# A change to a kernel

A Trainium2 kernel in Tile for eight cores. Each change is traced through the code before it is run; then its result is given, and at the end why.

## The reference

~~~python
import numpy as np
import jax
import jax.numpy as jnp
def _softmax(x, axis=-1):
    return jax.nn.softmax(x, axis=axis)
def _gelu(x):
    return jax.nn.gelu(x, approximate=True)
def _silu(x):
    return jax.nn.silu(x)
def _sigmoid(x):
    return jax.nn.sigmoid(x)
def _layernorm(x, axis=-1, eps=1e-5):
    m = jnp.mean(x, axis=axis, keepdims=True)
    v = jnp.var(x, axis=axis, keepdims=True)
    return (x - m) / jnp.sqrt(v + eps)
def _scatter_add(tgt, idx, src, axis=0):
    return tgt.at[idx].add(src)
def _segment_sum(src, seg, n):
    return jax.ops.segment_sum(src, seg, n)
kernel_name = 'mk_conv_seq_d1_conv_nchw128_649724'
def setup_float32(seed: int = 0):
    np.random.seed(seed)
    _w = jnp.asarray
    def _rec_inputs():
        import jax
        import jax.numpy as jnp
        _gk = jax.random.key(0)
        x = -0.0003482 + 1 * jax.random.normal(jax.random.fold_in(_gk, 1), (16, 128, 96, 96), jnp.float32)
        return x
    x = _rec_inputs()
    def _L0_conv_setup():
        import jax, jax.numpy as jnp
        import numpy as np
        from jax import lax
        B, C, H, W = (16, 128, 96, 96)
        HEADS = 8
        HEAD_DIM = C // HEADS
        HID = 4 * C
        EPS = 1e-05
        def _layernorm(x, w, b):
            mu = jnp.mean(x, axis=-1, keepdims=True)
            var = jnp.mean(jnp.square(x - mu), axis=-1, keepdims=True)
            return (x - mu) / jnp.sqrt(var + EPS) * w + b
        def _l2norm(x):
            n = jnp.sqrt(jnp.sum(jnp.square(x), axis=-1, keepdims=True))
            return x / jnp.maximum(n, 1e-12)
        def _attention(xn, wq, wk, wv, wp):
            b, h, w, c = xn.shape
            q = xn @ wq.T
            k = xn @ wk.T
            v = xn @ wv.T
            def split(t):
                return t.reshape(b, h * w, HEADS, HEAD_DIM).transpose(0, 2, 3, 1)
            q, k, v = (split(q), split(k), split(v))
            q = _l2norm(q)
            k = _l2norm(k)
            scale = HEAD_DIM ** (-0.5)
            attn = jnp.einsum('bhcn,bhdn->bhcd', q, k) * scale
            attn = jax.nn.softmax(attn, axis=-1)
            out = jnp.einsum('bhcd,bhdn->bhcn', attn, v)
            out = out.transpose(0, 3, 1, 2).reshape(b, h, w, c)
            return out @ wp.T
        def _ffn(xn_nchw, w_in, w_dw, w_out):
            h1 = jnp.einsum('bchw,oc->bohw', xn_nchw, w_in[:, :, 0, 0])
            h2 = lax.conv_general_dilated(h1, w_dw, window_strides=(1, 1), padding=((1, 1), (1, 1)), dimension_numbers=('NCHW', 'OIHW', 'NCHW'), feature_group_count=HID)
            h3 = jax.nn.gelu(h2, approximate=False)
            return jnp.einsum('bchw,oc->bohw', h3, w_out[:, :, 0, 0])
        key = jax.random.key(0)
        ks = jax.random.split(key, 12)
        def lin(k, o, i):
            return (jax.random.normal(k, (o, i), jnp.float32) / np.sqrt(i)).astype(jnp.float32)
        return {'x': jax.random.normal(ks[0], (B, C, H, W), jnp.float32), 'ln1_w': jnp.ones((C,), jnp.float32), 'ln1_b': jnp.zeros((C,), jnp.float32), 'wq': lin(ks[1], C, C), 'wk': lin(ks[2], C, C), 'wv': lin(ks[3], C, C), 'wp': lin(ks[4], C, C), 'ln2_w': jnp.ones((C,), jnp.float32), 'ln2_b': jnp.zeros((C,), jnp.float32), 'w_in': (jax.random.normal(ks[5], (HID, C, 1, 1), jnp.float32) / np.sqrt(C)).astype(jnp.float32), 'w_dw': (jax.random.normal(ks[6], (HID, 1, 3, 3), jnp.float32) / 3.0).astype(jnp.float32), 'w_out': (jax.random.normal(ks[7], (C, HID, 1, 1), jnp.float32) / np.sqrt(HID)).astype(jnp.float32)}
    _L0_conv_all = _L0_conv_setup()
    _L0_conv_in = {k: v for k, v in _L0_conv_all.items() if k in ('ln1_w', 'ln1_b', 'wq', 'wk', 'wv', 'wp', 'ln2_w', 'ln2_b', 'w_in', 'w_dw', 'w_out', )}
    del _L0_conv_all
    return {
        "x": x,
        "L0_conv_ln1_w": _L0_conv_in["ln1_w"],
        "L0_conv_ln1_b": _L0_conv_in["ln1_b"],
        "L0_conv_wq": _L0_conv_in["wq"],
        "L0_conv_wk": _L0_conv_in["wk"],
        "L0_conv_wv": _L0_conv_in["wv"],
        "L0_conv_wp": _L0_conv_in["wp"],
        "L0_conv_ln2_w": _L0_conv_in["ln2_w"],
        "L0_conv_ln2_b": _L0_conv_in["ln2_b"],
        "L0_conv_w_in": _L0_conv_in["w_in"],
        "L0_conv_w_dw": _L0_conv_in["w_dw"],
        "L0_conv_w_out": _L0_conv_in["w_out"],
    }
def reference_float32(x, L0_conv_ln1_w, L0_conv_ln1_b, L0_conv_wq, L0_conv_wk, L0_conv_wv, L0_conv_wp, L0_conv_ln2_w, L0_conv_ln2_b, L0_conv_w_in, L0_conv_w_dw, L0_conv_w_out):
    import jax
    import jax.numpy as jnp
    def _L0_conv_ref(x, ln1_w, ln1_b, wq, wk, wv, wp, ln2_w, ln2_b, w_in, w_dw, w_out):
        import jax, jax.numpy as jnp
        import numpy as np
        from jax import lax
        B, C, H, W = (16, 128, 96, 96)
        HEADS = 8
        HEAD_DIM = C // HEADS
        HID = 4 * C
        EPS = 1e-05
        def _layernorm(x, w, b):
            mu = jnp.mean(x, axis=-1, keepdims=True)
            var = jnp.mean(jnp.square(x - mu), axis=-1, keepdims=True)
            return (x - mu) / jnp.sqrt(var + EPS) * w + b
        def _l2norm(x):
            n = jnp.sqrt(jnp.sum(jnp.square(x), axis=-1, keepdims=True))
            return x / jnp.maximum(n, 1e-12)
        def _attention(xn, wq, wk, wv, wp):
            b, h, w, c = xn.shape
            q = xn @ wq.T
            k = xn @ wk.T
            v = xn @ wv.T
            def split(t):
                return t.reshape(b, h * w, HEADS, HEAD_DIM).transpose(0, 2, 3, 1)
            q, k, v = (split(q), split(k), split(v))
            q = _l2norm(q)
            k = _l2norm(k)
            scale = HEAD_DIM ** (-0.5)
            attn = jnp.einsum('bhcn,bhdn->bhcd', q, k) * scale
            attn = jax.nn.softmax(attn, axis=-1)
            out = jnp.einsum('bhcd,bhdn->bhcn', attn, v)
            out = out.transpose(0, 3, 1, 2).reshape(b, h, w, c)
            return out @ wp.T
        def _ffn(xn_nchw, w_in, w_dw, w_out):
            h1 = jnp.einsum('bchw,oc->bohw', xn_nchw, w_in[:, :, 0, 0])
            h2 = lax.conv_general_dilated(h1, w_dw, window_strides=(1, 1), padding=((1, 1), (1, 1)), dimension_numbers=('NCHW', 'OIHW', 'NCHW'), feature_group_count=HID)
            h3 = jax.nn.gelu(h2, approximate=False)
            return jnp.einsum('bchw,oc->bohw', h3, w_out[:, :, 0, 0])
        x_hwc = x.transpose(0, 2, 3, 1)
        xn1 = _layernorm(x_hwc, ln1_w, ln1_b)
        attn_out = _attention(xn1, wq, wk, wv, wp)
        x = x + attn_out.transpose(0, 3, 1, 2)
        x_hwc = x.transpose(0, 2, 3, 1)
        xn2 = _layernorm(x_hwc, ln2_w, ln2_b).transpose(0, 3, 1, 2)
        x = x + _ffn(xn2, w_in, w_dw, w_out)
        return x
    def _gn(v, G=32, eps=1e-5):
        B_, C_, H_, W_ = v.shape
        g = v.reshape(B_, G, C_ // G, H_, W_)
        m = jnp.mean(g, axis=(2, 3, 4), keepdims=True)
        s = jnp.var(g, axis=(2, 3, 4), keepdims=True)
        return ((g - m) / jnp.sqrt(s + eps)).reshape(v.shape)
    def _ln_c(v, eps=1e-6):
        m = jnp.mean(v, axis=1, keepdims=True)
        s = jnp.var(v, axis=1, keepdims=True)
        return (v - m) / jnp.sqrt(s + eps)
    def _ln_t(v, eps=1e-5):
        m = jnp.mean(v, axis=-1, keepdims=True)
        s = jnp.var(v, axis=-1, keepdims=True)
        return (v - m) / jnp.sqrt(s + eps)
    def _to_tokens(v):
        B_, C_, H_, W_ = v.shape
        return v.reshape(B_, C_, H_ * W_).transpose(0, 2, 1)
    def _from_tokens(t, like):
        B_, C_, H_, W_ = like.shape
        return t.transpose(0, 2, 1).reshape(B_, C_, H_, W_)
    x = _L0_conv_ref(x, L0_conv_ln1_w, L0_conv_ln1_b, L0_conv_wq, L0_conv_wk, L0_conv_wv, L0_conv_wp, L0_conv_ln2_w, L0_conv_ln2_b, L0_conv_w_in, L0_conv_w_dw, L0_conv_w_out)
    return x
def setup_inputs():
    return {k: jnp.asarray(v).astype(jnp.bfloat16) for k, v in setup_float32(0).items()}
def reference(**inputs):
    out = reference_float32(**{k: v.astype(jnp.float32) for k, v in inputs.items()})
    return jax.tree.map(lambda v: v.astype(jnp.bfloat16), out)
~~~

## The kernel

This version passes the check below. Lines that stand in the diff are not repeated here, as marked.

~~~python
import concourse.bass as bass
import concourse.tile as tile
from concourse import mybir
from concourse.libnrt import PhysicalAddress, logical_to_physical_core_id
from concourse.kernels.custom_comms.operand import get_peer_info
F32 = mybir.dt.float32
BF = mybir.dt.bfloat16
H16 = mybir.dt.float16
I32 = mybir.dt.int32
ALU = mybir.AluOpType
ACTF = mybir.ActivationFunctionType
ENG = mybir.EngineType
AX = mybir.AxisListType
C, H, W = 128, 96, 96
NT = H * W
IMGS = 2
NCH = 6
CR = H // NCH
CT = CR * W
HT = 384
TT = CT // 128
NB = 4
VW = 100
EPS = 1e-5
P = "L0_conv_"
def input_shard_spec():
    return {"x": (("core_a", "core_b", "hbm"), None, None, None)}
def kernel(tc, ins, outs):
    nc = tc.nc
# ... lines 30 to 35 stand in the diff
        const = ctx.enter_context(tc.tile_pool(name="const", bufs=1))
        work = ctx.enter_context(tc.tile_pool(name="work", bufs=2))
        psum = ctx.enter_context(tc.tile_pool(name="psum", bufs=2, space=bass.MemoryType.PSUM))
        def pair(dt=F32):
            w = 512 if dt == F32 else 1024
# ... lines 41 to 47 stand in the diff
            for k in range(NCH):
                SP.dma_start(out=xs[i][:, k * CT:(k + 1) * CT], in_=xi[:, k * CT:(k + 1) * CT])
        def load(name, ap, shape, dt=BF):
            t = const.tile(shape, dt, name=name)
            S.dma_start(out=t[:], in_=ap)
            return t
        wqkv = const.tile([128, 4, 128], BF, name="wqkv")
        for n, key in enumerate(("wq", "wk", "wv", "wp")):
            S.dma_start(out=wqkv[:, n, :], in_=ins[P + key][:, :])
        w_in = load("w_in", ins[P + "w_in"].rearrange("(b o) i p q -> o b (i p q)", b=NB), [128, NB, 128])
        w_dw = load("w_dw", ins[P + "w_dw"].rearrange("(b o) i y z -> o b (i y) z", b=NB), [128, NB, 3, 3])
        w_out = load("w_out", ins[P + "w_out"].rearrange("o i p q -> o (i p q)"), [128, 512])
        lnp_b = const.tile([128, 4], BF, name="lnp_b")
        for n, key in enumerate(("ln1_w", "ln1_b", "ln2_w", "ln2_b")):
            S.dma_start(out=lnp_b[:, n:n + 1], in_=ins[P + key].rearrange("(c o) -> c o", o=1))
        ident = const.tile([128, 128], BF, name="ident")
        identf = const.tile([128, 128], F32, name="identf")
        identh = const.tile([128, 128], H16, name="identh")
        G.memset(identf[:], 0.0)
        G.affine_select(out=identf[:], in_=identf[:], compare_op=ALU.not_equal, fill=1.0, base=0,
                        pattern=[[-1, 128]], channel_multiplier=1)
        cmat = const.tile([128, 128], BF, name="cmat")
        V.tensor_scalar(out=cmat[:], in0=identf[:], scalar1=-1.0 / 128, scalar2=None, op0=ALU.add)
        V.tensor_copy(out=ident[:], in_=identf[:])
        V.tensor_copy(out=identh[:], in_=identf[:])
        onesd = const.tile([128, 1], BF, name="onesd")
        V.memset(onesd[:], 1.0 / 128)
        onesf = const.tile([128, 1], F32, name="onesf")
        V.memset(onesf[:], 1.0)
        nhalf = const.tile([128, TT], F32, name="nhalf")
        G.memset(nhalf[:], -0.5)
        mask = const.tile([128, 8, 16], F32, name="mask")
        G.memset(mask[:], 0.0)
        G.affine_select(out=mask[:], in_=mask[:], compare_op=ALU.is_ge, fill=-1e30, base=0,
                        pattern=[[-16, 8], [0, 16]], channel_multiplier=1)
        G.affine_select(out=mask[:], in_=mask[:], compare_op=ALU.is_ge, fill=-1e30, base=15,
                        pattern=[[16, 8], [0, 16]], channel_multiplier=-1)
# ... lines 85 to 92 stand in the diff
                    o = (2 * p + h) * HT
# ... lines 94 to 100 stand in the diff
            ve = work.tile([128, TT], F32, name="ve", bufs=3)
            V.tensor_scalar(out=ve[:], in0=vp[:, 0:TT], scalar1=EPS, scalar2=None, op0=ALU.add)
            r = work.tile([128, TT], F32, name="r", bufs=3)
            if first:
                S.activation(r[:], ve[:], ACTF.Sqrt)
                V.reciprocal(ve[:], r[:])
                r = ve
            else:
# ... lines 109 to 116 stand in the diff
                    for t in range(3):
                        PE.matmul(ps[:, h, t * 128:(t + 1) * 128], lhsT=R[:, (2 * p + h) * 3 + t, :],
                                  rhs=ident[:], start=True, stop=True)
                sl = slice(2 * p * HT, 2 * (p + 1) * HT)
                V.tensor_tensor(out=dst[:, sl].rearrange("c (h t) -> c h t", h=2),
                                in0=xc[:, sl].rearrange("c (h t) -> c h t", h=2),
                                in1=ps[:, :, 0:HT], op=ALU.mult)
        zb = [const.tile([128, H + 2, W], BF, name=f"z{i}") for i in range(IMGS)]
        for i in range(IMGS):
            G.memset(zb[i][:, 0, :], 0.0)
# ... lines 127 to 149 stand in the diff
        aw = {}
        def attn_weights():
            tp = pair(BF)
            for n in range(4):
                PE.transpose(tp[:, 0, n * 128:(n + 1) * 128], wqkv[:, n, :], ident[:])
            wT = work.tile([128, 2, 128], F32, name="wqkT", tag="pr", bufs=1)
            V.tensor_copy(out=wT[:], in_=tp[:, 0, 0:256].rearrange("p (a b) -> p a b", a=2))
            wpT = const.tile([128, 128], F32, name="wpT")
            V.tensor_copy(out=wpT[:], in_=tp[:, 0, 384:512])
            wvf = const.tile([128, 128], F32, name="wvf")
            V.tensor_copy(out=wvf[:], in_=wqkv[:, 2, :])
            aT = const.tile([128, 256], F32, name="aT")
            V.tensor_scalar(out=aT[:], in0=wT[:].rearrange("p a b -> p (a b)"), scalar1=ln1w, scalar2=None, op0=ALU.mult)
            bp = one()
            PE.matmul(bp[0:1, 0:256], lhsT=ln1b, rhs=wT[:].rearrange("p a b -> p (a b)"), start=True, stop=True)
            brow = const.tile([1, 256], F32, name="brow")
            V.tensor_copy(out=brow[:], in_=bp[0:1, 0:256])
            aw.update(wpT=wpT, wvf=wvf, aT=aT, brow=brow)
        mts = {}
        def attention(i):
            aT, brow, wpT, wvf = (aw[n] for n in ("aT", "brow", "wpT", "wvf"))
            gs = work.tile([128, 129], F32, name="gs", bufs=1)
            V.tensor_copy(out=gs[:], in_=gps[i][:, 0:129])
            ps = one()
# ... lines 174 to 184 stand in the diff
            V.scalar_tensor_tensor(out=qk0[:], in0=brow[:], scalar=float(NT), in1=ps[0:1, 0:256], op0=ALU.mult, op1=ALU.add)
            pr = work.tile([128, 256], F32, name="pr", tag="pr", bufs=1)
# ... lines 187 to 192 stand in the diff
                PE.matmul(ps[:, n:n + 1], lhsT=pr0[:, n * 128:(n + 1) * 128], rhs=onesf[0:1, :], start=False, stop=True)
            n2 = work.tile([128, 2], F32, name="n2", bufs=1)
            V.tensor_scalar(out=n2[:], in0=ps[:, 0:2], scalar1=1e-24, scalar2=None, op0=ALU.max)
            rn = work.tile([128, 2], F32, name="rn", bufs=1)
# ... lines 197 to 207 stand in the diff
            V.scalar_tensor_tensor(out=lg[:], in0=ps[:, 0:128], scalar=rq[:], in1=mask[:].rearrange("p a b -> p (a b)"),
                                   op0=ALU.mult, op1=ALU.add)
            mx = work.tile([128, 1], F32, name="mx", bufs=1)
            V.tensor_reduce(out=mx[:], in_=lg[:], axis=AX.X, op=ALU.max, negate=True)
            ex = work.tile([128, 128], F32, name="ex", bufs=1)
            sm = work.tile([128, 1], F32, name="sm", bufs=1)
            S.activation(ex[:], lg[:], ACTF.Exp, bias=mx[:], accum_out=sm[:])
            rs = work.tile([128, 1], F32, name="rs", bufs=1)
# ... lines 216 to 236 stand in the diff
            wf = const.tile([128, NB, 3, 3], F32, name="wf")
            V.tensor_copy(out=wf[:], in_=w_dw[:])
            u = const.tile([128, NB, 6, 3], F32, name="u")
            g0, g1, g2 = (wf[:, :, n, :] for n in range(3))
            t = const.tile([128, NB, 3], F32, name="ut")
            def ts(o, i0, s):
                V.tensor_scalar(out=o, in0=i0, scalar1=s, scalar2=None, op0=ALU.mult)
            def stt(o, i0, s, i1):
                V.scalar_tensor_tensor(out=o, in0=i0, scalar=s, in1=i1, op0=ALU.mult, op1=ALU.add)
            ts(u[:, :, 0, :], g0, 0.25)
            V.tensor_tensor(out=t[:], in0=g0, in1=g2, op=ALU.add)
            ts(t[:], t[:], -1.0 / 6)
            stt(u[:, :, 1, :], g1, -1.0 / 6, t[:])
            stt(u[:, :, 2, :], g1, 1.0 / 6, t[:])
            t2 = const.tile([128, NB, 3], F32, name="ut2")
            ts(t2[:], g0, 1.0 / 24)
            stt(t2[:], g2, 1.0 / 6, t2[:])
            stt(u[:, :, 3, :], g1, 1.0 / 12, t2[:])
            stt(u[:, :, 4, :], g1, -1.0 / 12, t2[:])
            V.tensor_copy(out=u[:, :, 5, :], in_=g2)
            for b in range(NB):
                wu = work.tile([128, 18, 128], H16, name="wu", tag="h3", bufs=2)
                G.tensor_tensor(out=wu[:], in0=w_in[:, b, :].unsqueeze(1).to_broadcast([128, 18, 128]),
                                in1=u[:, b, :, :].rearrange("p a b -> p (a b)").unsqueeze(2).to_broadcast([128, 18, 128]),
                                op=ALU.mult)
                for g in range(3):
                    ps = pair(H16)
                    for n in range(6):
# ... lines 265 to 278 stand in the diff
                    o = (2 * p + h) * HT
# ... lines 280 to 300 stand in the diff
            Dv = D[:].rearrange("c i t w -> c t i w")
            V.tensor_tensor(out=Dv, in0=z[:, r0 + 2:r0 + 18, :].rearrange("c (t i) w -> c t i w", i=4),
                            in1=z[:, r0:r0 + 16, :].rearrange("c (t i) w -> c t i w", i=4), op=ALU.subtract)
            D4 = work.tile([128, 2, 4, W], H16, name="D4", tag="h768", bufs=2)
            V.tensor_scalar(out=D4[:], in0=D[:, 0:2], scalar1=4.0, scalar2=None, op0=ALU.mult)
            for n, j in enumerate((0, 5)):
                V.tensor_tensor(out=vo(j), in0=D[:, 2 + n], in1=D4[:, n], op=ALU.subtract)
            D2 = work.tile([128, 4, W], H16, name="D2", bufs=1)
            V.tensor_scalar(out=D2[:], in0=D[:, 1], scalar1=2.0, scalar2=None, op0=ALU.mult)
            G.tensor_tensor(out=vo(3), in0=D[:, 2], in1=D2[:], op=ALU.add)
# ... lines 311 to 432 stand in the diff
~~~

## The check

Each version is built for the chip and then run in the instruction-level simulator with its race detector on. The run must end, and the outputs must be finite and agree with the reference within bounds. A version can fail by a data race, a semaphore race, a deadlock, NaN or inf, wrong values, a read of memory that it has not written, or a refusal by the build. The simulator fills memory that was never written with NaN and refuses most reads of bytes that still belong to an earlier tile. Tile gives a tile its slot at its first write; tiles of one tag take their slots in the order in which the code first writes them, while other ready work may be reordered; a deadlock over slots is found when the kernel is built.

## Change 1, to the kernel above

~~~diff
--- before.py
+++ after.py
@@ -30,6 +30,7 @@
     x, out = ins["x"], outs[0]
     V, S, G, PE, SP = nc.vector, nc.scalar, nc.gpsimd, nc.tensor, nc.sync
     NK = IMGS * NCH
+    chunks = [(i, k) for i in range(IMGS) for k in range(NCH)]
     recv = nc.dram_tensor("recv", [NK, 7, 128, CT], BF)
     import contextlib
     with contextlib.ExitStack() as ctx:
@@ -41,7 +42,7 @@
             return psum.tile([128, 2, w], dt, name="pair", tag="pair", bufs=3)
         def one(dt=F32):
             w = 512 if dt == F32 else 1024
-            return psum.tile([128, w], dt, name="one", tag="one", bufs=2)
+            return psum.tile([128, w], dt, name="one", tag="one", bufs=1)
         xs = [const.tile([128, NT], BF, name=f"x{i}") for i in range(IMGS)]
         for i in range(IMGS):
             xi = x[i].rearrange("c h w -> c (h w)")
@@ -85,8 +86,9 @@
         lnp = const.tile([128, 4], F32, name="lnp")
         V.tensor_copy(out=lnp[:], in_=lnp_b[:])
         ln1w, ln1b, ln2w, ln2b = (lnp[:, n:n + 1] for n in range(4))
-        def ln_stats(src, first):
-            xc = work.tile([128, CT], BF, name="xc", bufs=2)
+        st_ = {}
+        def ln_center(key, src, first):
+            xc = work.tile([128, CT], BF, name="xc", bufs=3)
             for p in range(2):
                 ps = pair()
                 for h in range(2):
@@ -94,7 +96,13 @@
                     PE.matmul(ps[:, h, 0:HT], lhsT=cmat[:], rhs=src[:, o:o + HT], start=True, stop=True)
                 S.copy(xc[:, 2 * p * HT:2 * (p + 1) * HT].rearrange("c (h t) -> c h t", h=2), ps[:, :, 0:HT])
             sq = work.tile([128, CT], BF, name="sq", bufs=2)
-            (V if first else G).tensor_tensor(out=sq[:], in0=xc[:], in1=xc[:], op=ALU.mult)
+            if first:
+                V.tensor_tensor(out=sq[:], in0=xc[:], in1=xc[:], op=ALU.mult)
+            else:
+                S.activation(sq[:], xc[:], ACTF.Square)
+            st_[key] = [xc, sq]
+        def ln_rstd(key, first):
+            xc, sq = st_[key]
             vp = one()
             for j in range(TT):
                 PE.matmul(vp[:, j:j + 1], lhsT=sq[:, j * 128:(j + 1) * 128], rhs=onesd[:], start=True, stop=True)
@@ -109,8 +117,9 @@
                 G.tensor_tensor(out=r[:], in0=ve[:], in1=nhalf[:], op=ALU.pow)
             R = work.tile([128, TT, 128], BF, name="R", bufs=2)
             G.tensor_copy(out=R[:], in_=r[:].unsqueeze(2).to_broadcast([128, TT, 128]))
-            return xc, R
-        def ln_apply(xc, R, dst):
+            st_[key] = [xc, R]
+        def ln_apply(key, dst):
+            xc, R = st_.pop(key)
             for p in range(2):
                 ps = pair()
                 for h in range(2):
@@ -127,23 +136,30 @@
             G.memset(zb[i][:, H + 1, :], 0.0)
         def zrows(i, k):
             return zb[i][:, 1 + k * CR:1 + (k + 1) * CR, :].rearrange("c h w -> c (h w)")
+        def xcols(i, k):
+            return xs[i][:, k * CT:(k + 1) * CT]
         XW = 132
-        xTs = [const.tile([128, TT, XW], BF, name=f"xT{n}") for n in range(2)]
-        for t in xTs:
-            G.memset(t[:, :, 128:129], 1.0)
-        gps = {}
-        def p1_chunk(i, k):
-            xc, R = ln_stats(xs[i][:, k * CT:(k + 1) * CT], True)
-            zz = zrows(i, k)
-            ln_apply(xc, R, zz)
+        gps, xTs = {}, {}
+        def p1_a(n):
+            ln_center(n, xcols(*chunks[n]), True)
+        def p1_b(n):
+            ln_rstd(n, True)
+        def p1_c(n):
+            ln_apply(n, zrows(*chunks[n]))
+        def p1_d(n):
+            zz = zrows(*chunks[n])
             ps = pair(BF)
             for j in range(TT):
                 PE.transpose(ps[:, j // 6, (j % 6) * 128:(j % 6 + 1) * 128], zz[:, j * 128:(j + 1) * 128], ident[:])
-            xT = xTs[(i * NCH + k) % 2]
+            xT = xTs[n] = work.tile([128, TT, XW], BF, name="xT", tag="Sm", bufs=2)
+            G.memset(xT[:, :, 128:129], 1.0)
             S.copy(xT[:, :, 0:128].rearrange("p (a b) c -> p a b c", a=2),
                    ps[:, :, 0:768].rearrange("p a (b c) -> p a b c", c=128))
+        def p1_e(n):
+            i, k = chunks[n]
+            xT = xTs.pop(n)
             if k == 0:
-                gps[i] = one()
+                gps[i] = psum.tile([128, 512], F32, name="gram", tag="gram", bufs=1)
             for j in range(TT):
                 PE.matmul(gps[i][:, 0:129], lhsT=xT[:, j, 0:128], rhs=xT[:, j, 0:129],
                           start=k == 0 and j == 0, stop=k == NCH - 1 and j == TT - 1)
@@ -174,11 +190,13 @@
             PE.matmul(ps[0:1, 0:128], lhsT=gs[:, 128:129], rhs=identf[:], start=True, stop=True)
             srow = work.tile([1, 128], F32, name="srow", bufs=1)
             V.tensor_copy(out=srow[:], in_=ps[0:1, 0:128])
+            yield
             ps = one()
             PE.matmul(ps[:, 0:256], lhsT=gs[:, 0:128], rhs=aT[:], start=True, stop=False)
             PE.matmul(ps[:, 0:256], lhsT=srow[:], rhs=brow[:], start=False, stop=True)
             qk = work.tile([128, 256], F32, name="qk", bufs=1)
             V.tensor_copy(out=qk[:], in_=ps[:, 0:256])
+            yield
             ps = one()
             PE.matmul(ps[0:1, 0:256], lhsT=gs[:, 128:129], rhs=aT[:], start=True, stop=True)
             qk0 = work.tile([1, 256], F32, name="qk0", bufs=1)
@@ -187,6 +205,7 @@
             V.tensor_tensor(out=pr[:], in0=qk[:], in1=aT[:], op=ALU.mult)
             pr0 = work.tile([1, 256], F32, name="pr0", bufs=1)
             V.tensor_tensor(out=pr0[:], in0=qk0[:], in1=brow[:], op=ALU.mult)
+            yield
             ps = one()
             for n in range(2):
                 PE.matmul(ps[:, n:n + 1], lhsT=pr[:, n * 128:(n + 1) * 128], rhs=onesf[:], start=True, stop=False)
@@ -197,11 +216,13 @@
             G.tensor_tensor(out=rn[:], in0=n2[:], in1=nhalf[:, 0:2], op=ALU.pow)
             rq = work.tile([128, 1], F32, name="rq", bufs=1)
             V.tensor_scalar(out=rq[:], in0=rn[:, 0:1], scalar1=0.25, scalar2=None, op0=ALU.mult)
+            yield
             ps = one()
             PE.matmul(ps[:, 0:128], lhsT=qk[:, 128:256], rhs=aT[:, 0:128], start=True, stop=False)
             PE.matmul(ps[:, 0:128], lhsT=qk0[:, 128:256], rhs=brow[:, 0:128], start=False, stop=True)
             st = work.tile([128, 128], F32, name="st", tag="st", bufs=1)
             V.tensor_scalar(out=st[:], in0=ps[:, 0:128], scalar1=rn[:, 1:2], scalar2=None, op0=ALU.mult)
+            yield
             ps = one()
             PE.matmul(ps[:, 0:128], lhsT=st[:], rhs=identf[:], start=True, stop=True)
             lg = work.tile([128, 128], F32, name="lg", tag="lg", bufs=1)
@@ -216,21 +237,25 @@
             V.reciprocal(rs[:], sm[:])
             at = work.tile([128, 128], F32, name="at", tag="lg", bufs=1)
             V.tensor_scalar(out=at[:], in0=ex[:], scalar1=rs[:], scalar2=None, op0=ALU.mult)
+            yield
             ps = one()
             PE.matmul(ps[:, 0:128], lhsT=at[:], rhs=wpT[:], start=True, stop=True)
             t1 = work.tile([128, 128], F32, name="t1", tag="st", bufs=1)
             V.tensor_copy(out=t1[:], in_=ps[:, 0:128])
+            yield
             ps = one()
             PE.matmul(ps[:, 0:128], lhsT=wvf[:], rhs=t1[:], start=True, stop=True)
             mf = work.tile([128, 128], F32, name="mf", bufs=1)
             V.tensor_copy(out=mf[:], in_=ps[:, 0:128])
             mt = const.tile([128, 128], BF, name=f"mt{i}")
             V.tensor_scalar(out=mt[:], in0=ps[:, 0:128], scalar1=ln1w, scalar2=None, op0=ALU.mult)
+            yield
             ps = one()
             PE.matmul(ps[:, 0:1], lhsT=mf[:], rhs=ln1b, start=True, stop=True)
             cst = const.tile([128, 1], F32, name=f"cst{i}")
             V.tensor_copy(out=cst[:], in_=ps[:, 0:1])
             mts[i] = (mt, cst)
+            yield
         UT = const.tile([128, NB, 18, 128], H16, name="UT")
         woT = const.tile([128, NB, 128], BF, name="woT")
         def ffn_weights():
@@ -265,14 +290,15 @@
                         PE.transpose(ps[:, n // 3, (n % 3) * 128:(n % 3 + 1) * 128], wu[:, g * 6 + n, :], identh[:])
                     S.copy(UT[:, b, g * 6:(g + 1) * 6, :].rearrange("p (a b) c -> p a b c", a=2),
                            ps[:, :, 0:384].rearrange("p a (b c) -> p a b c", c=128))
+                    yield
             tp = one(BF)
             for b in range(NB):
                 PE.transpose(tp[:, b * 128:(b + 1) * 128], w_out[:, b * 128:(b + 1) * 128], ident[:])
             V.tensor_copy(out=woT[:].rearrange("p a b -> p (a b)"), in_=tp[:, 0:512])
-        def p2_chunk(i, k):
+        def p2_a(n):
+            i, k = chunks[n]
             mt, cst = mts[i]
-            zz = zrows(i, k)
-            xk = xs[i][:, k * CT:(k + 1) * CT]
+            zz, xk = zrows(i, k), xcols(i, k)
             for p in range(2):
                 ps = pair()
                 for h in range(2):
@@ -280,21 +306,25 @@
                     PE.matmul(ps[:, h, 0:HT], lhsT=mt[:], rhs=zz[:, o:o + HT], start=True, stop=True)
                 xv = xk[:, 2 * p * HT:2 * (p + 1) * HT].rearrange("c (h t) -> c h t", h=2)
                 V.scalar_tensor_tensor(out=xv, in0=ps[:, :, 0:HT], scalar=cst[:], in1=xv, op0=ALU.add, op1=ALU.add)
-            xc, R = ln_stats(xk, False)
-            return lambda: (
-                ln_apply(xc, R, zz),
-                G.tensor_scalar(out=zz, in0=zz, scalar1=ln2w, scalar2=ln2b, op0=ALU.mult, op1=ALU.add),
-            )
+        def p2_b(n):
+            ln_center(("2", n), xcols(*chunks[n]), False)
+        def p2_c(n):
+            ln_rstd(("2", n), False)
+        def p2_d(n):
+            zz = zrows(*chunks[n])
+            ln_apply(("2", n), zz)
+            G.tensor_scalar(out=zz, in0=zz, scalar1=ln2w, scalar2=ln2b, op0=ALU.mult, op1=ALU.add)
         Vt = [const.tile([128, 6, 4, VW], H16, name=f"V{n}") for n in range(2)]
         for t in Vt:
             G.memset(t[:, :, :, 0:2], 0.0)
             G.memset(t[:, :, :, 98:100], 0.0)
-        def v_chunk(i, k):
-            vt = Vt[(i * NCH + k) % 2]
+        def v_chunk(n):
+            i, k = chunks[n]
+            vt = Vt[n % 2]
             z = zb[i]
             r0 = k * CR
-            def rows(lo, n):
-                return z[:, r0 + lo:r0 + lo + 16, :].rearrange("c (t i) w -> c i t w", i=4)[:, 0:n]
+            def bass_rows(ap):
+                return ap[:, 0:13:4, :]
             def vo(j):
                 return vt[:, j, :, 2:98]
             D = work.tile([128, 4, 4, W], H16, name="D", bufs=1)
@@ -311,122 +341,128 @@
             G.tensor_tensor(out=vo(4), in0=D[:, 2], in1=D2[:], op=ALU.subtract)
             z4 = work.tile([128, 2, 4, W], H16, name="z4", tag="h768", bufs=2)
             fe = work.tile([128, 2, 4, W], H16, name="fe", bufs=1)
-            for n in range(2):
-                zlo = z[:, r0 + 1 + n:r0 + 1 + n + 16, :].rearrange("c (t i) w -> c i t w", i=4)[:, 0]
-                V.tensor_scalar(out=z4[:, n], in0=zlo, scalar1=4.0, scalar2=None, op0=ALU.mult)
-                if n == 0:
-                    zhi = z[:, r0 + 2:r0 + 18, :].rearrange("c (t i) w -> c i t w", i=4)[:, 1]
-                else:
-                    zhi = z[:, r0 + 2:r0 + 18, :].rearrange("c (t i) w -> c i t w", i=4)[:, 2]
-                V.tensor_tensor(out=fe[:, n], in0=zhi, in1=z4[:, n], op=ALU.subtract)
+            for e in range(2):
+                lo = z[:, r0 + 1 + e:r0 + 1 + e + 13, :]
+                zlo = bass_rows(lo)
+                zhi = bass_rows(z[:, r0 + 3 + e:r0 + 3 + e + 13, :])
+                V.tensor_scalar(out=z4[:, e], in0=zlo, scalar1=4.0, scalar2=None, op0=ALU.mult)
+                V.tensor_tensor(out=fe[:, e], in0=zhi, in1=z4[:, e], op=ALU.subtract)
             G.tensor_tensor(out=vo(1), in0=fe[:, 1], in1=fe[:, 0], op=ALU.add)
             G.tensor_tensor(out=vo(2), in0=fe[:, 1], in1=fe[:, 0], op=ALU.subtract)
-        h3s = {}
-        def unit(i, k, b):
-            n = i * NCH + k
+        h3s, sms = {}, {}
+        def unit(n, b):
             if b == 0:
-                h3s[n] = work.tile([128, NB, CT], BF, name="h3", tag="h3", bufs=2)
-            vt = Vt[n % 2]
-            Sm = work.tile([128, 6, HT], H16, name="Sm", bufs=2)
-            for js, dst in (((1, 2), Sm[:, 0:4].rearrange("c (a b) t -> c a b t", b=2)[:, :, 0]),
-                            ((3, 4), Sm[:, 0:4].rearrange("c (a b) t -> c a b t", b=2)[:, :, 1]),
-                            ((0, 5), Sm[:, 4:6])):
+                h3s[n] = work.tile([128, 4, NB, HT], BF, name="h3", tag="h3", bufs=2)
+            if b % 2 == 0:
+                sms[n] = work.tile([128, 6, 2, HT], H16, name="Sm", tag="Sm", bufs=2)
+            vt, Sm = Vt[n % 2], sms[n]
+            low = Sm[:, 0:4].rearrange("c (a e) b t -> c a e b t", e=2)
+            for js, dst in (((1, 2), low[:, :, 0, b % 2]), ((3, 4), low[:, :, 1, b % 2]), ((5, 0), Sm[:, 4:6, b % 2])):
                 ps = pair()
                 for h, j in enumerate(js):
                     for dx in range(3):
                         PE.matmul(ps[:, h, 0:HT], lhsT=UT[:, b, j * 3 + dx, :], rhs=vt[:, j, :, 1 + dx:97 + dx],
                                   start=dx == 0, stop=dx == 2)
                 S.copy(dst, ps[:, :, 0:HT])
-            ac = work.tile([128, 2, HT], H16, name="ac", bufs=2)
-            bd = work.tile([128, 2, HT], H16, name="bd", bufs=2)
-            V.tensor_tensor(out=ac[:], in0=Sm[:, 0:2], in1=Sm[:, 2:4], op=ALU.add)
-            (G if b % 2 else V).tensor_tensor(out=bd[:], in0=Sm[:, 0:2], in1=Sm[:, 2:4], op=ALU.subtract)
-            T = work.tile([128, 2, HT], H16, name="T", bufs=2)
-            V.tensor_tensor(out=T[:, 0], in0=ac[:, 0], in1=ac[:, 1], op=ALU.add)
-            V.scalar_tensor_tensor(out=T[:, 1], in0=bd[:, 1], scalar=8.0, in1=bd[:, 0], op0=ALU.mult, op1=ALU.add)
-            Y = work.tile([128, 4, 4, W], H16, name="Y", bufs=2)
-            def yv(q):
-                return Y[:, :, q, :]
-            def s3(ap):
-                return ap.rearrange("c (t w) -> c t w", w=W)
-            V.tensor_tensor(out=yv(0), in0=s3(T[:, 0]), in1=s3(Sm[:, 4]), op=ALU.add)
-            V.tensor_tensor(out=yv(3), in0=s3(T[:, 1]), in1=s3(Sm[:, 5]), op=ALU.add)
-            V.scalar_tensor_tensor(out=yv(1), in0=s3(bd[:, 1]), scalar=2.0, in1=s3(bd[:, 0]), op0=ALU.mult, op1=ALU.add)
-            V.scalar_tensor_tensor(out=yv(2), in0=s3(ac[:, 1]), scalar=4.0, in1=s3(ac[:, 0]), op0=ALU.mult, op1=ALU.add)
-            S.activation(h3s[n][:, b, :], Y[:].rearrange("c t i w -> c (t i w)"), ACTF.Gelu)
-        osb = {}
-        def project(i, k):
-            n = i * NCH + k
+        def combine(n, s):
+            Sm = sms.pop(n)
+            Q = work.tile([128, 5, 2 * HT], H16, name="Q", bufs=2)
+            X = work.tile([128, 2, 2 * HT], H16, name="X", bufs=1)
+            M = Sm[:].rearrange("c s b t -> c s (b t)")
+            V.tensor_tensor(out=Q[:, 0:3:2], in0=M[:, 0:2], in1=M[:, 2:4], op=ALU.subtract)
+            V.tensor_tensor(out=Q[:, 1:5:3], in0=M[:, 0:2], in1=M[:, 2:4], op=ALU.add)
+            G.tensor_scalar(out=X[:, 0], in0=Q[:, 2], scalar1=2.0, scalar2=0.0, op0=ALU.mult, op1=ALU.add)
+            G.tensor_scalar(out=X[:, 1], in0=Q[:, 4], scalar1=4.0, scalar2=0.0, op0=ALU.mult, op1=ALU.add)
+            V.tensor_scalar(out=Q[:, 3], in0=Q[:, 2], scalar1=8.0, scalar2=None, op0=ALU.mult)
+            V.tensor_tensor(out=M[:, 2:4], in0=Q[:, 0:2], in1=Q[:, 3:5], op=ALU.add)
+            V.tensor_tensor(out=M[:, 4:6], in0=M[:, 2:4], in1=M[:, 4:6], op=ALU.add)
+            V.tensor_tensor(out=M[:, 0:2], in0=Q[:, 0:2], in1=X[:], op=ALU.add)
+            for e in range(2):
+                S.activation(h3s[n][:, 2 * e:2 * e + 2, 2 * s:2 * s + 2, :], Sm[:, 4 * e:4 * e + 2], ACTF.Gelu)
+        def project(n):
+            i, k = chunks[n]
             h3 = h3s.pop(n)
-            ob = work.tile([128, CT], BF, name="ob", bufs=3)
-            for q in range(3):
-                ps = one()
-                for b in range(NB):
-                    PE.matmul(ps[:, 0:512], lhsT=woT[:, b, :], rhs=h3[:, b, q * 512:(q + 1) * 512],
-                              start=b == 0, stop=b == NB - 1)
-                V.tensor_tensor(out=ob[:, q * 512:(q + 1) * 512], in0=ps[:, 0:512],
-                                in1=xs[i][:, k * CT + q * 512:k * CT + (q + 1) * 512], op=ALU.add)
-            osb[n] = ob
+            xr = xcols(i, k).rearrange("c (t i w) -> c i t w", i=4, w=W)
+            for slots, rows in (((0, 1), slice(1, 3)), ((3, 2), slice(0, 4, 3))):
+                ps = pair()
+                for h, q in enumerate(slots):
+                    for b in range(NB):
+                        PE.matmul(ps[:, h, 0:HT], lhsT=woT[:, b, :], rhs=h3[:, q, b, :], start=b == 0, stop=b == NB - 1)
+                V.tensor_tensor(out=xr[:, rows], in0=ps[:, :, 0:HT].rearrange("c a (t w) -> c a t w", w=W),
+                                in1=xr[:, rows], op=ALU.add)
         outv = out.rearrange("n c h w -> n c (h w)")
-        def send(cc, i, k):
-            n = i * NCH + k
-            ob = osb.pop(n)
-            cols = slice(k * CT, (k + 1) * CT)
-            SP.dma_start(out=outv[i, :, cols], in_=ob[:])
+        def peer_of(arm, rank):
+            return PhysicalAddress.from_phys(
+                logical_to_physical_core_id(arm.logical - arm.logical % 8 + rank, arm.node_id_4), node_id=arm.node_id_4)
+        def send(cc, n):
+            i, k = chunks[n]
+            ob = xcols(i, k)
+            SP.dma_start(out=outv[i, :, k * CT:(k + 1) * CT], in_=ob)
             for arm in tc.SwitchCoreId([ENG.Pool]):
                 rank = arm.logical % 8
                 if rank:
-                    root = PhysicalAddress.from_phys(
-                        logical_to_physical_core_id(arm.logical - rank, arm.node_id_4), node_id=arm.node_id_4)
-                    peer = get_peer_info(arm.pa, root)
-                    cc.remote_dma(recv[n, rank - 1], ob[:], remote_sem=cc.sems[n], pid=peer.peer_pid,
+                    peer = get_peer_info(arm.pa, peer_of(arm, 0))
+                    cc.remote_dma(recv[n, rank - 1], ob, remote_sem=cc.sems[n], pid=peer.peer_pid,
                                   routing_id=peer.peer_routing_id, dma_engine_mask=peer.peer_dma_mask)
                 elif n == 0:
-                    cc.wait_entry_barrier(synchronizes=[ob[:]])
+                    cc.wait_entry_barrier(synchronizes=[ob])
         def collect(cc, ns):
             for arm in tc.SwitchCoreId([ENG.Pool, ENG.SP]):
                 if arm.logical % 8 == 0:
                     for n in ns:
-                        i, k = divmod(n, NCH)
-                        total = 0
-                        for r in range(1, 8):
-                            src = PhysicalAddress.from_phys(
-                                logical_to_physical_core_id(arm.logical + r, arm.node_id_4), node_id=arm.node_id_4)
-                            total += get_peer_info(src, arm.pa).peer_dma_mask.bit_count()
+                        i, k = chunks[n]
+                        total = sum(get_peer_info(peer_of(arm, r), arm.pa).peer_dma_mask.bit_count() for r in range(1, 8))
                         cc.wait_inc(cc.sems[n], total, acquire=[recv[n]])
                         dst = outv.rearrange("(r a) c t -> a r c t", a=IMGS)[i, 1:8, :, k * CT:(k + 1) * CT]
                         SP.dma_start(out=dst, in_=recv[n])
-        for k in range(NCH):
-            p1_chunk(0, k)
-            if k == 1:
+        def run(gen, steps):
+            for _ in range(steps):
+                if next(gen, gen) is gen:
+                    return
+        weights = ffn_weights()
+        att = [attention(0), attention(1)]
+        for t in range(NK + 6):
+            if t == 2:
                 attn_weights()
-            if k == 2:
-                ffn_weights()
-        attention(0)
-        for k in range(NCH):
-            p1_chunk(1, k)
-        chunks = [(i, k) for i in range(IMGS) for k in range(NCH)]
-        p2_chunk(0, 0)()
-        p2_chunk(0, 1)()
-        v_chunk(0, 0)
-        attention(1)
+            for d, stage in ((4, p1_e), (3, p1_d), (2, p1_c), (1, p1_b), (0, p1_a)):
+                if 0 <= t - d < NK:
+                    stage(t - d)
+                if t >= NCH + 4:
+                    run(att[0], 1)
+                if t >= 2:
+                    run(weights, 1)
+            if t >= 13:
+                for d, stage in ((3, p2_d), (2, p2_c), (1, p2_b), (0, p2_a)):
+                    if 0 <= t - 13 - d < 3:
+                        stage(t - 13 - d)
+        run(weights, 99)
+        v_chunk(0)
         with tc.collective(replica_groups=[list(range(8))], shared_outs=[recv[:]], sems=NK) as cc:
-            for n, (i, k) in enumerate(chunks):
-                fin = None
-                for b in range(NB):
-                    unit(i, k, b)
-                    if b == 0:
-                        if n + 2 < NK:
-                            fin = p2_chunk(*chunks[n + 2])
-                        if n > 0:
-                            project(*chunks[n - 1])
-                            send(cc, *chunks[n - 1])
-                    if b == 1 and fin:
-                        fin()
-                    if b == 2 and n + 1 < NK:
-                        v_chunk(*chunks[n + 1])
-                if n >= 2:
-                    pass
-            project(*chunks[-1])
-            send(cc, *chunks[-1])
-            collect(cc, range(NK))
+            for n in range(NK):
+                ahead = n + 3
+                if n > 0 and ahead - 1 < NK:
+                    p2_d(ahead - 1)
+                run(att[1], 3)
+                unit(n, 0)
+                run(att[1], 3)
+                if ahead < NK:
+                    p2_a(ahead)
+                unit(n, 1)
+                combine(n, 0)
+                if n > 0:
+                    project(n - 1)
+                    send(cc, n - 1)
+                    if n > 2:
+                        collect(cc, [n - 3])
+                unit(n, 2)
+                if ahead < NK:
+                    p2_b(ahead)
+                if n + 1 < NK:
+                    v_chunk(n + 1)
+                unit(n, 3)
+                if ahead < NK:
+                    p2_c(ahead)
+                combine(n, 1)
+            project(NK - 1)
+            send(cc, NK - 1)
+            collect(cc, [NK - 3, NK - 2, NK - 1])
~~~

### Trace

1. Hunks in order.
- `chunks`: list of 12 (image, chunk) pairs.
- `one`: two buffers become one.
- `ln_stats` splits into `ln_center`, `ln_rstd` and `ln_apply` over `st_`; `xc` goes to 3 buffers; the second squaring moves to ScalarE.
- Phase 1 splits into `p1_a`..`p1_e`; `xT` moves to tag "Sm"; the Gram sum gets tag "gram", bufs=1.
- `attention` and `ffn_weights` become generators.
- Phase 2 splits into `p2_a`..`p2_d`.
- `v_chunk`: new slices for `zlo` and `zhi`.
- `unit`, `combine`, `project`: new layouts of `Sm`, `h3`, `Q`, `X`; the residual is added in place in `xs`.
- `send` reads `xs`; `collect` is spread over the loop.
- A new driver loop `range(NK + 6)` and a new main loop.

2. PSUM. `pair` is [128,2,512] fp32, two banks, times 3 is 6; `one` 1; `gram` 1. The total is 8 of 8 banks, so it fits.

3. SBUF, per partition in bytes, rounded to 32.
- const: xs 36864, zb 37632, Vt 9600, UT 18432, woT+wqkv+w_in+w_out 4096, w_dw 96, lnp pair 64, the identities and cmat 1280, ones 64, nhalf 64, mask 512, wpT+wvf+aT+brow 3072, mt and cst 576, wf/u/ut/ut2 576. Sum 112928.
- work: xc 9216, sq 6144, R 6144, ve and r 384, attention tiles 7392, h3 24576, Sm 18432, Q 15360, X 3072, D 3072, h768 3072, D2 768, fe 1536. Sum 99168.
- Total 212096. The Trainium skill's SBUF page leaves about 208 KiB usable. It fits by about 700 bytes, and against the passing kernel the change is -3072-192+3072, that is -192 bytes net (minus xTs, ac, bd, T, Y, ob; plus xc, Sm, Q, X).

4. Gram slot. At t=10, `p1_e(6)` writes `gps[1]` before `run(att[0],1)` emits `V.tensor_copy(out=gs[:], in_=gps[i][:, 0:129])` for image 0. Does one slot deadlock? The copy needs only the matmuls of chunks 0..5 (the last at t=9) and the free tile `gs`; it is on VectorE and waits for nothing of `gps[1]`. It can be placed while the `gps[1]` matmul waits for the release. No cycle.

5. `one` with a single slot. Each segment between `yield`s fills `ps` and drains it before the next `one()`: `srow`, `qk`, `qk0`, `n2`, `st`, `lg`, `t1`, `mf`/`mt`, `cst`. `vp` is drained by `ve` inside `ln_rstd`. No two are held across each other.

6. Tag "Sm". `xT` n is written by `p1_d(n)` and last read by `p1_e(n)` one trip later, ahead of the next `p1_d`. Columns 0:128 come from `S.copy` and 128 from `G.memset`, which is all the `0:129` read needs. In the main loop `combine(n, 0)` pops the tile before `unit(n, 2)` makes the next. Two slots suffice.

7. Tag "h3". `h3[n]` is first written in `combine(n, 0)` and last read in `project(n)`, called after `combine(n+1, 0)`. Two are live; the third, in `combine(n+2, 0)`, follows `project(n)`. Closed.

8. Algebra of `combine`. `low` puts products 1,2 at slots 0,2 and 3,4 at slots 1,3; slots 4,5 hold products 5,0. Then Q0=m1-m2, Q2=m3-m4, Q1=m1+m2, Q4=m3+m4, X=(2·Q2, 4·Q4), Q3=8·Q2. M[2:4]=(Q0+8Q2, Q1+Q4); M[4:6] adds m5 and m0, giving rows 3 and 0. M[0:2] gives rows 1 and 2. `project` sends slots 0,1 to `slice(1, 3)` and slots 3,2 to `slice(0, 4, 3)`, rows 0 and 3. Correct.

9. `v_chunk`. `ap[:, 0:13:4, :]` gives 4 rows. For e=0 the rows are r0+1+4t and r0+3+4t, for e=1 r0+2+4t and r0+4+4t, as before. The largest bound, r0=80, is 97 of 98. In range.

10. Operand legality. GpSimd's new work (`X`, the `xT` memset) is SBUF only; ScalarE's Square is SBUF to SBUF; `project` has one PSUM input per VectorE instruction. Legal.

11. Collective. `collect(cc, [n - 3])` for n=3..11 takes chunks 0..8, the final call 9..11: each semaphore is waited on once. Peers do not wait for the root's collects. `send(n-1)` reads `xs` after `project(n-1)`, and nothing writes that chunk afterwards (`p2_a` of it ran at least two trips earlier). Closed.

12. Attention readiness. `attention` has 9 yields. `att[0]` runs five steps per trip from t=10, so `mts[0]` is set in t=11, before `p2_a(0)` at t=13. `att[1]` takes 6 steps at n=0 and the rest at n=1; `p2_a(6)` comes at n=3. Closed.

13. Phase 2 coverage: is each stage called for each chunk? In the prologue `for t in range(NK + 6)` with NK=12 gives t=0..17, and a stage runs where `0 <= t - 13 - d < 3`.
- `p2_a`, d=0: t=13,14,15 for chunks 0,1,2.
- `p2_b`, d=1: t=14,15,16 for chunks 0,1,2.
- `p2_c`, d=2: t=15,16,17 for chunks 0,1,2.
- `p2_d`, d=3: t=16 for chunk 0, t=17 for chunk 1. Chunk 2 needs t=18, which the range does not reach.

Main loop: `if n > 0 and ahead - 1 < NK: p2_d(ahead - 1)` with ahead=n+3. At n=0 it is skipped, though ahead-1 is 2. At n=1 it calls `p2_d(3)`, at n=9 `p2_d(11)`. The others are complete: `p2_a`, `p2_b`, `p2_c` run for 3..11 at n=0..8. So `p2_d(2)` is never called.

14. What that leaves. `p2_d` is the only phase-2 write of `zrows`: `ln_apply(("2", n), zz)` and the scaling by `ln2w`, `ln2b`. For chunk 2 of image 0, rows 33..48 of `zb[0]` keep the phase-1 values from `p1_c(2)`, the first layer norm of x without the attention residual. They are written and finite, so no NaN and no unwritten read. `xc` and `R` of `("2", 2)` stay in `st_` unread; their slots still free after their last accessors, so no slot deadlock follows.

15. Reach of the fault. `v_chunk(2)` reads those rows as its body, `v_chunk(1)` and `v_chunk(3)` one row each as halo. The FFN of 16 image rows thus uses LN1(x) for LN2(x + attention). The logits are small (normalised q and k, scale 0.25), so the softmax over 16 channels is near uniform and the attention output has a spread of about 0.25 against x of 1. The normalised input is off by roughly a quarter, the FFN output by roughly 0.15 to 0.2 per element over a twelfth of each core's output, with maxima several times that. bf16 rounding is far smaller.

16. Weighing. Space, banks, slots, algebra and semaphores close. The missing `p2_d(2)` is certain on every schedule and every core, and gives finite numbers that are off. The only doubt is how wide the bounds are. The forecast is wrong values.

Verdict before the run: it gives wrong values (chance of passing: 6 in 100).

### Result

The version gave wrong values.

~~~text
AssertionError: relative error 3.841594e-02 > 2e-2
assert 0.03841594104266848 < 0.02
~~~

## Trying a fix

Step 13 found it: `p2_d(2)` is never called. The message's relative error 3.841594e-02 against 2e-2 is the finite deviation of steps 14 and 15. The repair must call it once before `v_chunk(1)` reads its halo row; dropping `n > 0` does so, matching the main loop's cadence.

~~~diff
--- before.py
+++ after.py
@@ -441,5 +441,5 @@
             for n in range(NK):
                 ahead = n + 3
-                if n > 0 and ahead - 1 < NK:
+                if ahead - 1 < NK:
                     p2_d(ahead - 1)
                 run(att[1], 3)
~~~

At n=0 the patched guard calls `p2_d(2)` after `p2_c(2)` of t=17 and before `v_chunk(1)`; n=1 to 9 still cover chunks 3 to 11. No `work` tile is added: `xc` and `R` already exist and are now read by `ln_apply`, and the extra `pair` tiles drain at once. One chunk of twelve explains the size of the error. The remaining risk is a small second error hidden under it, or a race on the new order, both unlikely. Chance of passing: 92 in 100.

The patched version passed the check.

The patched version passed, so with `p2_d(2)` called the outputs agree within the bounds, though it was not run on a chip. The patch cures the fault and gives up nothing of the change. The code shows another place to mend: `range(NK + 7)` would reach `p2_d(2)` at t=18 in the prologue, with the main loop's guard left as it was; no run tested that.

## Why change 1 failed

A stage split between a prologue and a main loop has to run once for every chunk, and the two parts have to meet without a gap. That is plain loop arithmetic from the code. A chip would be wrong in the same rows, since the missing call is missing from the program.

In the kernel before the change, `fin = p2_chunk(*chunks[n + 2])` and `fin()` reached chunk 2 at n=0.

The trace in hindsight. Step 13 decided it, and steps 14 and 15 followed it to finite wrong values; the result settles step 16's doubt about the bounds.

Step 1 is false in one detail: `ln_apply` already stood beside `ln_stats`, which splits into `ln_center` and `ln_rstd` alone.

Step 7 is true of `h3` but incomplete. Tag "h3" is also used by `wu` in `ffn_weights`, which the step omits; those tiles come before the main loop's `h3`, so two slots still suffice.

Step 15's error sizes are estimates.

To carry over. When a pipeline's stages are split between a prologue and a main loop, list for each stage the indices that each part calls and check that together they cover every chunk once, above all where a guard skips the first trip.
